# A change to a kernel

A Trainium2 kernel in Tile. Each change is traced through the code before it is run; then its result is given, and at the end why.

## The inputs

From the reference program:

~~~python
kernel_name = 'mk_conv_attn_hybrid_d4_conv_nchw96_c501c8'
~~~

The reference program's inputs, by name, type and shape:

~~~text
x: float32 [4, 96, 64, 64]
L0_conv_norm1_g: float32 [96]
L0_conv_norm1_b: float32 [96]
L0_conv_in_proj_w: float32 [384, 96]
L0_conv_in_proj_b: float32 [384]
L0_conv_conv_w: float32 [192, 1, 3, 3]
L0_conv_conv_b: float32 [192]
L0_conv_x_proj_w: float32 [4, 38, 192]
L0_conv_dt_projs_w: float32 [4, 192, 6]
L0_conv_dt_projs_b: float32 [4, 192]
L0_conv_A_logs: float32 [4, 192, 16]
L0_conv_Ds: float32 [4, 192]
L0_conv_out_norm_g: float32 [192]
L0_conv_out_norm_b: float32 [192]
L0_conv_out_proj_w: float32 [96, 192]
L0_conv_out_proj_b: float32 [96]
L0_conv_norm2_g: float32 [96]
L0_conv_norm2_b: float32 [96]
L0_conv_mlp_w1: float32 [384, 96]
L0_conv_mlp_b1: float32 [384]
L0_conv_mlp_w2: float32 [96, 384]
L0_conv_mlp_b2: float32 [96]
L1_conv_in_proj_w: float32 [192, 96]
L1_conv_conv_w: float32 [96, 1, 3, 3]
L1_conv_conv_b: float32 [96]
L1_conv_x_proj_w: float32 [2, 8, 96]
L1_conv_dt_proj_w: float32 [2, 96, 6]
L1_conv_dt_proj_b: float32 [2, 96]
L1_conv_A_logs: float32 [192, 1]
L1_conv_Ds: float32 [192]
L1_conv_out_norm_w: float32 [96]
L1_conv_out_norm_b: float32 [96]
L1_conv_out_proj_w: float32 [96, 96]
L1_conv_scale_w: float32 [1, 96, 1, 1]
L2_attn_w1: float32 [192, 96]
L2_attn_bn1_gamma: float32 [192]
L2_attn_bn1_beta: float32 [192]
L2_attn_bn1_mean: float32 [192]
L2_attn_bn1_var: float32 [192]
L2_attn_r: float32 [192, 192]
L2_attn_i: float32 [192, 192]
L2_attn_rb: float32 [192]
L2_attn_ib: float32 [192]
L2_attn_w2: float32 [96, 192]
L2_attn_bn2_gamma: float32 [96]
L2_attn_bn2_beta: float32 [96]
L2_attn_bn2_mean: float32 [96]
L2_attn_bn2_var: float32 [96]
L2_ffn_W1: float32 [384, 96]
L2_ffn_b1: float32 [384]
L2_ffn_W2: float32 [96, 384]
L2_ffn_b2: float32 [96]
L3_attn_Wqkv: float32 [96, 288]
L3_attn_bqkv: float32 [288]
L3_attn_Wff: float32 [96, 96]
L3_attn_bff: float32 [96]
L3_ffn_W1: float32 [384, 96]
L3_ffn_b1: float32 [384]
L3_ffn_W2: float32 [96, 384]
L3_ffn_b2: float32 [96]
~~~

## The kernel

This version passes the check below. Parts that the changes do not touch are left out, as marked.

~~~python
from collections import deque
from contextlib import ExitStack
import numpy as np
import concourse.bass as bass
import concourse.tile as tile
from concourse import mybir
from concourse.masks import make_identity
from concourse._compat import with_exitstack
F32 = mybir.dt.float32
F16 = mybir.dt.float16
E5M2 = mybir.dt.float8e5
AF = mybir.ActivationFunctionType
ALU = mybir.AluOpType
PSUM = bass.MemoryType.PSUM
DRAM = bass.MemoryType.DRAM
B, C, HH, WW = 4, 96, 64, 64
L = HH * WW
DI = 192
NS = 16
CH = 512
NCH = L // CH
EPS = 1e-5
DIRS = (0, 1, 3, 2)
POOL_OUT = (5, 10, 10, 10)
RATE = (1.0, 1.0, 1.0, 1.0)
_VECS = [
    ("g1", 1), ("b1", 1), ("bi01", 1), ("bi2", 1), ("bz01", 1), ("bz2", 1),
    ("cw01", 9), ("cw2", 9), ("cb01", 1), ("cb2", 1), ("dtb01", 4), ("dtb2", 4), ("A", 96),
    ("D01", 4), ("D2", 4), ("og01", 1), ("ob01", 1), ("ob2", 1), ("opb", 1), ("g2", 1), ("b2", 1),
    ("mb1", 3), ("mb2", 1),
    ("l1cw", 9), ("l1cb", 1), ("l1dtb", 2), ("l1A", 2), ("l1D", 2), ("l1ob", 1), ("l1sc", 1),
    ("bn2", 4), ("f2b1", 3), ("f3b1", 3), ("f2b2", 1), ("f3b2", 1), ("bff", 1),
]
_COL, _n = {}, 0
for _name, _w in _VECS:
    _COL[_name] = (_n, _w)
    _n += _w
NVEC = _n
@with_exitstack
def tile_hybrid(ctx: ExitStack, tc: tile.TileContext, I: dict, out: bass.AP):
    nc = tc.nc
    spent = dict(pe=0.0, act=0.0, dve=0.0)
    def size(ap):
        return int(np.prod(ap.shape[1:]))
    def mm(o, lhsT, rhs, **kw):
        spent["pe"] += size(rhs) * (1.7e-3 if rhs.dtype == F32 else 0.43e-3)
        nc.tensor.matmul(o, lhsT=lhsT, rhs=rhs, **kw)
    dve = nc.vector
    pool = nc.gpsimd
    dma = nc.sync.dma_start
    def pools(*specs):
        st = ExitStack()
        got = [st.enter_context(tc.tile_pool(**s)) for s in specs]
        return st, got
    def sb(name, bufs=1, side=None):
        return dict(name=name, bufs=bufs, reuse_waits="tile", **(dict(side=side) if side else {}))
    def right(name, bufs=1):
        return sb(name, bufs, "right")
    def psum(name, bufs):
        return dict(name=name, bufs=bufs, space=PSUM)
    table = [None]
    def act(o, i, func, **kw):
        if func in (AF.Exp, AF.Ln):
            if table[0] != "ln exp":
                nc.scalar.preload_act_table_set("natural_log_exp_and_others")
            table[0] = "ln exp"
        elif func in (AF.Silu, AF.Gelu, AF.Softplus):
            if table[0] != func:
                spent["act"] += 2.6
            table[0] = func
        spent["act"] += 0.25 + size(o) * 0.86e-3
        nc.scalar.activation(o, i, func, **kw)
    def copy(o, i):
        spent["act"] += 0.15 + size(o) * 0.86e-3
        nc.scalar.copy(o, i)
    def rsqrt(o, i):
        rows = o.shape[0]
        act(o, i, AF.Ln, bias=eps[0:rows])
        act(o, o, AF.Exp, scale=-0.5)
    ctx.enter_context(tc.manual_schedule())
    const = ctx.enter_context(tc.tile_pool(name="const", bufs=1))
    dram = ctx.enter_context(tc.tile_pool(name="dram", bufs=1, space=DRAM))
    put_off = []
    def later(fn, us=0.7):
        spent["dve"] += us
        put_off.append(fn)
    def flush():
        for fn in put_off:
            fn()
        put_off.clear()
    class Now:
        ps = None
        width = 1
        held = 0
    def bank(name):
        return Now.ps.tile([128, 512], F32, tag="c", name=name)
    def run(tasks, w, ahead=1, ready=None):
        groups = [tasks[i : i + w] for i in range(0, len(tasks), w)]
        loaded = 0
        def load(upto):
            nonlocal loaded
            while loaded < min(upto, len(groups)) and (ready is None or ready(loaded)):
                for t in groups[loaded]:
                    next(t)
                loaded += 1
        def idle():
            for _ in range(3):
                load(ahead)
                yield
        load(ahead)
        yield from idle()
        for i, live in enumerate(groups):
            if loaded <= i:
                while loaded <= i:
                    load(i + 1)
                    yield
                yield from idle()
            while live:
                load(i + 1 + ahead)
                live = [t for t in live if next(t, live) is not live]
                if live:
                    yield
    def cvec(shape, name):
        return const.tile(shape, F32, name=name)
    vec = cvec([128, NVEC], "vec")
    dma(vec, I["vec"])
    def V(name, rows=slice(0, 128), j=0, n=1):
        c, w = _COL[name]
        assert j + n <= w
        return vec[rows, c + j : c + j + n]
    rC, lo64, hi64 = slice(0, C), slice(0, 64), slice(64, 128)
    eps = cvec([128, 1], "eps")
    dve.memset(eps, EPS)
    zero = cvec([128, 1], "zero")
    dve.memset(zero, 0.0)
    idup = cvec([128, 32], "idup")
    cen = cvec([C, C], "cen")
    dma(cen, I["c_cen"])
    avg = cvec([C, C], "avg")
    dma(avg, I["c_avg"])
    win = cvec([C, 2 * DI], "win")
    fold = cvec([128, 7], "fold")
    negA = cvec([128, 96], "negA")
    l1A = cvec([128, 2], "l1A")
    dsum = cvec([128, 3], "dsum")
    m1 = cvec([C, 384], "m1")
    og_a = cvec([128, DI], "og_a")
    og_b = cvec([128, DI], "og_b")
    l1w = cvec([C, 2, C], "l1w")
    l1cen = cvec([C, 3, C], "l1cen")
    w1 = cvec([C + 1, DI], "w1")
    w2 = cvec([C, 2, C], "w2")
    bn2 = cvec([C, 2], "bn2")
    dg_d = dram.tile([128, 2, 9, 128], F32, name="dg_d")
    l1dg_d = dram.tile([C, 9, C], F32, name="l1dg_d")
    fq = {}
    def setup():
        st, (wk, ps) = pools(right("set"), psum("setp", 1))
        ident = wk.tile([128, 128], F32, name="ident")
        make_identity(nc, ident)
        for q in range(4):
            h = slice(32 * q, 32 * q + 32)
            dve.tensor_copy(idup[h], ident[h, h])
        wraw = wk.tile([C, 2 * DI], F32, name="wraw")
        dma(wraw, I["w_inT"])
        pool.tensor_scalar(win, wraw, V("g1", rC), None, ALU.mult)
        m1raw = wk.tile([C, 384], F32, name="m1raw")
        dma(m1raw, I["mlp1T"])
        pool.tensor_scalar(m1, m1raw, V("g2", rC), None, ALU.mult)
        pf = ps.tile([128, 8], F32, name="pf")
        mm(pf[:, 0:1], lhsT=wraw[:, 0:128], rhs=V("b1", rC), start=True, stop=True)
        mm(pf[:, 2:3], lhsT=wraw[:, 192:320], rhs=V("b1", rC), start=True, stop=True)
        for h in (lo64, hi64):
            mm(pf[h, 1:2], lhsT=wraw[:, 128:192], rhs=V("b1", rC), start=True, stop=True)
            mm(pf[h, 3:4], lhsT=wraw[:, 320:384], rhs=V("b1", rC), start=True, stop=True)
        for f in range(3):
            mm(pf[:, 4 + f : 5 + f], lhsT=m1raw[:, f * 128 : f * 128 + 128], rhs=V("b2", rC), start=True, stop=True)
        for j, v in enumerate((V("bi01"), V("bi2"), V("bz01"), V("bz2"))):
            dve.tensor_add(fold[:, j : j + 1], pf[:, j : j + 1], v)
        dve.tensor_add(fold[:, 4:7], pf[:, 4:7], V("mb1", n=3))
        dgs = wk.tile([128, 2, 9, 128], F32, name="dgs")
        for t in range(9):
            pool.tensor_scalar(dgs[:, 0, t, :], ident, V("cw01", j=t), None, ALU.mult)
            pool.tensor_scalar(dgs[:, 1, t, :], ident, V("cw2", j=t), None, ALU.mult)
        dma(dg_d, dgs)
        l1dg = wk.tile([C, 9, C], F32, name="l1dg")
        for t in range(9):
            pool.tensor_scalar(l1dg[:, t, :], ident[rC, rC], V("l1cw", rC, t), None, ALU.mult)
        dma(l1dg_d, l1dg)
        act(negA, V("A", n=96), AF.Exp)
        dve.tensor_scalar_mul(negA, negA, -1.0)
        act(l1A, V("l1A", n=2), AF.Exp)
        dve.tensor_scalar_mul(l1A, l1A, -1.0)
        dve.reduce_sum(dsum[:, 0:1], V("D01", n=4), axis=mybir.AxisListType.X)
        dve.reduce_sum(dsum[:, 1:2], V("D2", n=4), axis=mybir.AxisListType.X)
        dve.reduce_sum(dsum[rC, 2:3], V("l1D", rC, n=2), axis=mybir.AxisListType.X)
        row = wk.tile([128, DI], F32, name="row")
        dma(row, I["og"].partition_broadcast(128))
        cena = wk.tile([128, 2, DI], F32, name="cena")
        dma(cena, I["c_cen192"])
        pool.tensor_mul(og_a, cena[:, 0], row)
        pool.tensor_mul(og_b, cena[:, 1], row)
        for k in range(2):
            xpr = wk.tile([6, C], F32, name=f"xpr{k}")
            dma(xpr, I["l1_xp"][k, 0:6])
            dtr = wk.tile([6, C], F32, name=f"dtr{k}")
            dma(dtr, I["l1_dtw"][:, k])
            pw = ps.tile([128, 128], F32, name=f"pw{k}")
            mm(pw[rC, rC], lhsT=xpr, rhs=dtr, start=True, stop=True)
            dve.tensor_copy(l1w[:, k, :], pw[rC, rC])
        row1 = wk.tile([C, C], F32, name="row1")
        dma(row1, I["l1_og"].partition_broadcast(C))
        pool.tensor_scalar(l1cen[:, 0, :], cen, dsum[rC, 2:3], None, ALU.mult)
        pool.tensor_mul(l1cen[:, 1, :], cen, row1)
        pool.tensor_mul(l1cen[:, 2, :], l1cen[:, 0, :], row1)
        b1r = wk.tile([C + 1, 4, DI], F32, name="b1r")
        dma(b1r, I["bn1"].partition_broadcast(C + 1))
        dma(w1[rC], I["l2_w1T"])
        sc = wk.tile([C + 1, DI], F32, name="sc")
        rsqrt(sc, b1r[:, 3, :])
        dve.tensor_mul(sc, sc, b1r[:, 0, :])
        dve.tensor_mul(w1[rC], w1[rC], sc[rC])
        dve.tensor_mul(b1r[:, 2, :], b1r[:, 2, :], sc)
        dve.tensor_sub(w1[C : C + 1], b1r[C : C + 1, 1, :], b1r[C : C + 1, 2, :])
        b2r = wk.tile([C, 4, C], F32, name="b2r")
        dma(b2r, I["bn2"].partition_broadcast(C))
        dma(w2, I["l2_w2T"])
        sc2 = wk.tile([C, C], F32, name="sc2")
# ... lines 229 to 236 left out
        for lay in (2, 3):
            q1 = const.tile([C, 384], E5M2, name=f"q1_{lay}")
            q2 = const.tile([128, 3, C], E5M2, name=f"q2_{lay}")
            bf = const.tile([128, 4], F32, name=f"bf_{lay}")
            t1 = wk.tile([C, 384], F32, name=f"t1_{lay}")
            dma(t1, I[f"f{lay}_w1T"])
            dve.tensor_copy(q1, t1, saturate=False)
            t2 = wk.tile([128, 3, C], F32, name=f"t2_{lay}")
            dma(t2, I[f"f{lay}_w2T"])
            dve.tensor_copy(q2, t2, saturate=False)
            bq = wk.tile([128, 4], E5M2, name=f"bq_{lay}")
# ... lines 248 to 269 left out
    def halves(t):
        return [t[:, 0, :], t[:, 1, :]]
    def cols(c, n=512):
        return slice(c * 512, c * 512 + n)
    seqs = {}
    xh_ds, yin_ds = {}, {}
    def front(b, done):
        n = Now.width
        xh_d = xh_ds[b] = dram.tile([C, L], F32, name=f"xh_d{b}")
        yin_d = yin_ds[b] = dram.tile([DI, L], F32, name=f"yin_d{b}")
        st, (xp_,) = pools(right("xi"))
        xi01 = xp_.tile([128, L], F32, name="xi01")
        xi2 = xp_.tile([128, L // 2], F32, name="xi2")
        xw = xp_.tile([128, 2, 4, 80], F32, name="xw")
        dma(xw, I["xw"])
        dtw = xp_.tile([6, 4, DI], F32, name="dtw")
        dma(dtw, I["dtw"])
        st2, (fp, fl, fw) = pools(right("fp"), right("fl", 2 * n), right("fw", n))
        dg = fp.tile([128, 2, 9, 128], F32, name="dg")
        dma(dg, dg_d)
        xp01 = fp.tile([128, 66, 66], F32, name="xp01")
        xp2 = fp.tile([128, 34, 66], F32, name="xp2")
# ... lines 292 to 296 left out
        def project(m):
            x = fl.tile([C, 2, 512], F32, tag="x", name="x")
            dma(x, I["x"][b, :, m * 1024 : m * 1024 + 1024].rearrange("c (j f) -> c j f", j=2))
            yield
            xh = fw.tile([C, 2, 512], F32, tag="xh", name="xh")
            sq = fw.tile([C, 2, 512], F32, tag="sq", name="sq")
            rs = fw.tile([C, 2, 512], F32, tag="rs", name="rs")
# ... lines 304 to 329 left out
        def conv(two, m):
# ... lines 331 to 350 left out
            yo = fw.tile([128, 1024], F32, tag="xh", name="yo")
# ... lines 352 to 358 left out
        yield from run([project(m) for m in range(4)], n)
        yield from run([conv(0, m) for m in range(4)] + [conv(1, m) for m in range(2)], n)
        st2.close()
        st3, (xc_, pw) = pools(right("xc"), right("pw", n))
        xi2c = xc_.tile([128, L // 2], F32, name="xi2c")
# ... lines 364 to 368 left out
        def prepare(k, i):
            col = k % 2
            x2 = xi2c if col else xi2
            if i == 0:
                seqs[b, k] = (
                    dram.tile([DI, L], F32, name=f"dt_d{b}_{k}"),
                    dram.tile([DI, L], F32, name=f"u_d{b}_{k}"),
                    dram.tile([2, NS, L], F32, name=f"bc_d{b}_{k}"),
# ... lines 377 to 379 left out
            def chunk(ap, c, w):
                if not col:
                    return ap[:, c * 512 : c * 512 + 512]
                return ap.rearrange("p (h w) -> p w h", w=w)[:, 8 * c : 8 * c + 8, :]
            def like(ap):
                return ap.rearrange("p (w h) -> p w h", h=HH) if col else ap
            xd = pw.tile([80, 2, 512], F32, tag="xd", name="xd")
# ... lines 387 to 395 left out
            dt = pw.tile([128, 2, 512], F32, tag="dt", name="dt")
            u = pw.tile([128, 2, 512], F32, tag="u", name="u")
# ... lines 398 to 404 left out
            dt2 = pw.tile([128, 512], F32, tag="dt2", name="dt2")
            u2 = pw.tile([128, 512], F32, tag="u2", name="u2")
# ... lines 407 to 418 left out
        yield from run([prepare(k, i) for k in DIRS for i in range(4)], n)
# ... lines 420 to 423 left out
    def scan(pls, advance, need, last_pass):
# ... lines 425 to 427 left out
        tiles = [(ci, g, d) for ci, g in trios for d in range(3)]
        states, seq, bbs, ccs, hs, ws, py, y = {}, {}, {}, {}, {}, {}, {}, {}
        def start(ci):
            _, k, step = chunks[ci]
            return (NCH - 1 - step if k >= 2 else step) * CH
        def load_y(b):
            y_ds[b] = dram.tile([DI, L], F32, name=f"y_d{b}")
            y01 = yp.tile([128, L], F32, tag="y01", name="y01")
            y2 = yp.tile([128, L // 2], F32, tag="y2", name="y2")
            dma(y01, yin_ds[b][0:128])
            for h, s in enumerate((lo64, hi64)):
                dma(
                    y2[s].rearrange("c (a f) -> c a f", f=256),
                    yin_ds[b][128:192].rearrange("c (a p f) -> c p a f", p=2, f=256)[:, h],
                )
            y[b] = y01, y2
        def load_seq(ci):
# ... lines 445 to 449 left out
            if step == 0:
                states[b, k] = ck.tile([128, 24], F32, tag="state", name="state")
            got = []
            for q, tag in enumerate(("dt", "u")):
                t = ck.tile([128, 6, CH], F32, tag=tag, name=tag)
# ... lines 455 to 459 left out
        def load_bc(t, q):
            if t >= len(trios):
                return
            ci, g = trios[t]
            lo = start(ci)
            a = (ck3 if q == 0 else ck).tile([128, CH], F32, tag="bc"[q], name="bc"[q] * 2)
            src = seqs[chunks[ci][0:2]][2][q, 4 * g : 4 * g + 4, lo : lo + CH]
            for r in range(4):
                dma(a[32 * r : 32 * r + 32], src[r : r + 1].partition_broadcast(32))
            (bbs, ccs)[q][t] = a[:, None, :].to_broadcast([128, 2, CH])
        def flat(ap):
            return ap.rearrange("p a l -> p (a l)")
        def decay(i):
# ... lines 473 to 477 left out
            h = hs[i] = ph.tile([128, 2, CH], F32, tag="h", name="h")
# ... lines 479 to 486 left out
        def input_of(i):
            if i >= len(tiles):
                return
            ci, g, d = tiles[i]
            w = ws[i] = wk.tile([128, 2, CH], F32, tag="w", name="w")
            pool.tensor_mul(w, seq[ci][1][:, 2 * d : 2 * d + 2], bbs[i // 3])
        def sums(i):
# ... lines 494 to 496 left out
            if g == 0 and d == 1:
                py[ci] = [
                    ps.tile([128, 512], F32, tag="py01", name="py01"),
                    ps.tile([128, 256], F32, tag="py2", name="py2"),
# ... lines 501 to 586 left out
    def tail(b, stats):
        n = Now.width
        x1_d = x1_ds[b] = dram.tile([C, L], F32, name=f"x1_d{b}")
        xh_d, y_d = xh_ds[b], y_ds[b]
        st, (wp, ld, wk) = pools(right("tw"), right("tl", 2 * n), right("tk", n))
        wo = wp.tile([128, 2, C], F32, name="wo")
        dma(wo, I["out_projT"])
        m2 = wp.tile([128, 3, C], F32, name="m2")
        dma(m2, I["mlp2T"])
        cenr = wp.tile([128, 2, DI], F32, name="cenr")
        dma(cenr, I["c_cen192"])
        avg192 = wp.tile([128, 128], F32, name="avg192")
        dma(avg192, I["c_avg192"])
        def gate(p, r, z, off):
            dve.tensor_mul(p, p, r)
            dve.scalar_tensor_tensor(z, p, off, z, ALU.add, ALU.mult)
        def centred(p, rows, ca, cb, a, bb):
            m = slice(0, 128) if rows == 0 else slice(128, 192)
            mm(p, lhsT=ca[:, m], rhs=a, start=True, stop=False)
            mm(p, lhsT=cb[:, m], rhs=bb, start=False, stop=True)
        def task(m):
            s = slice(m * 1024, m * 1024 + 1024)
            def two(ap):
                return ap.rearrange("c (j f) -> c j f", j=2)
            xh = ld.tile([C, 2, 512], F32, tag="xh", name="xh")
            dma(xh, two(xh_d[:, s]))
            ya = ld.tile([128, 2, 512], F32, tag="ya", name="ya")
            dma(ya, two(y_d[0:128, s]))
            yb = ld.tile([128, 512], F32, tag="yb", name="yb")
            for j, h in enumerate((lo64, hi64)):
                dma(yb[h], y_d[128:192, cols(2 * m + j)])
            x = ld.tile([C, 2, 512], F32, tag="x", name="x")
            dma(x, two(I["x"][b, :, s]))
            yield
            za = wk.tile([128, 2, 512], F32, tag="za", name="za")
            zb = wk.tile([128, 512], F32, tag="zb", name="zb")
# ... lines 623 to 631 left out
            sa = wk.tile([128, 2, 512], F32, tag="sa", name="sa")
            sbb = wk.tile([128, 512], F32, tag="sb", name="sbb")
# ... lines 634 to 645 left out
            rs = wk.tile([128, 2, 512], F32, tag="rs", name="rs")
# ... lines 647 to 663 left out
            xr = wk.tile([C, 2, 512], F32, tag="xr", name="xr", bufs=2 * n)
# ... lines 665 to 674 left out
            hn = wk.tile([C, 2, 512], F32, tag="hn", name="hn")
            yield from ln(halves(xr), halves(hn), halves(sa[rC]), halves(rs[rC]))
            hid = wk.tile([128, 2, 3, 512], F32, tag="hid", name="hid")
# ... lines 678 to 687 left out
                def close(p=p, j=j):
                    dve.scalar_tensor_tensor(xr[:, j], p[rC], V("mb2", rC), xr[:, j], ALU.add, ALU.add)
                    dve.bn_stats(stats[:, 2 * m + j, :], xr[:, j])
# ... lines 691 to 694 left out
        def ready(grp):
            return all((b, 2 * m + j) in y_there for m in order[grp * n : grp * n + n] for j in range(2))
        yield from run([task(m) for m in order], n, ready=ready)
        st.close()
    def l1(b, stats, xa):
        n = Now.width
        x1_d = x1_ds[b]
        t_d = t_ds[b] = dram.tile([C, L], F32, name=f"t_d{b}")
        z_d = dram.tile([C, L], F32, name=f"z_d{b}")
        st, (wp,) = pools(right("l1"))
        w_in = wp.tile([C, DI], F32, name="w_in")
        dma(w_in, I["l1_inT"])
        w_out = wp.tile([C, C], F32, name="w_out")
        dma(w_out, I["l1_outT"])
        xpw = wp.tile([C, 2, 2], F32, name="xpw")
        dma(xpw, I["l1_bcT"])
        gavg = wp.tile([C, C], F32, name="gavg")
        dma(gavg, I["c_gavg"])
        bcw = wp.tile([C, 2, 2, C], F32, name="bcw")
        u = wp.tile([C, L], F32, name="u")
        y0 = wp.tile([C, L], F32, name="y0")
        gm = wp.tile([C, 6], F32, name="gm")
        mv = wp.tile([C, 2], F32, name="mv")
# ... lines 718 to 726 left out
            def means():
                dve.tensor_copy(gm[:, 0:1], p[rC, 0:1])
                dve.tensor_sub(gm[:, 1:2], mv[:, 0:1], gm[:, 0:1])
                dve.tensor_mul(gm[:, 1:2], gm[:, 1:2], gm[:, 1:2])
                dve.tensor_add(gm[:, 2:3], gm[:, 1:2], mv[:, 1:2])
# ... lines 732 to 736 left out
            def scale():
                dve.tensor_mul(gm[:, 4:5], gm[:, 0:1], gm[:, 3:4])
                dve.tensor_scalar_mul(gm[:, 4:5], gm[:, 4:5], -1.0)
# ... lines 740 to 742 left out
        def two(ap):
            return ap.rearrange("c (j f) -> c j f", j=2)
        st2, (xp_, ld, wk) = pools(right("l1x"), right("l1l", 2 * n), right("l1k", n))
        dg = xp_.tile([C, 9, C], F32, name="dg")
        dma(dg, l1dg_d)
        xp = xp_.tile([C, 66, 66], F32, name="xp")
# ... lines 749 to 751 left out
        def project(m):
            s = slice(m * 1024, m * 1024 + 1024)
            x = ld.tile([C, 2, 512], F32, tag="x", name="x")
            dma(x, two(x1_d[:, s]))
            yield
            xn = wk.tile([C, 2, 512], F32, tag="xn", name="xn")
# ... lines 758 to 764 left out
            z = wk.tile([C, 2, 512], F32, tag="z", name="z")
# ... lines 766 to 790 left out
        yield from run([project(m) for m in range(4)], n)
        yield from run([conv(m) for m in range(4)], n)
# ... lines 793 to 795 left out
        def states(k, m, order, w):
            dt = wk.tile([C, 2, 512], F32, tag="dt", name="dt")
            da = wk.tile([C, 2, 512], F32, tag="da", name="da")
# ... lines 799 to 812 left out
            def go(j):
                dve.tensor_tensor_scan(w[:, j, r], da[:, j, r], pB[j][:, r], carry.get(k, 0.0), ALU.mult, ALU.add)
                carry[k] = keep[:, j : j + 1]
                dve.tensor_copy(keep[:, j : j + 1], w[:, j, last : last + 1])
            keep = wk.tile([C, 2], F32, tag="keep", name="keep", bufs=2 * n)
# ... lines 818 to 825 left out
        def forward(m):
            yield
            w = two(y0[:, m * 1024 : m * 1024 + 1024])
            yield from states(0, m, (0, 1), w)
            yield
        def backward(m):
            s = slice(m * 1024, m * 1024 + 1024)
            z = ld.tile([C, 2, 512], F32, tag="z", name="z")
            dma(z, two(z_d[:, s]))
            x = ld.tile([C, 2, 512], F32, tag="x", name="x")
            dma(x, two(x1_d[:, s]))
            yield
            w = wk.tile([C, 2, 512], F32, tag="w", name="w")
# ... lines 839 to 842 left out
            def centred(p, ca, cd, j):
                mm(p, lhsT=ca, rhs=y[:, j], start=True, stop=False)
                mm(p, lhsT=cd, rhs=u[:, cols(2 * m + j)], start=False, stop=True)
# ... lines 846 to 859 left out
                def gate(p=p[rC], j=j):
                    dve.tensor_mul(p, p, rs[:, j])
                    dve.scalar_tensor_tensor(w[:, j], p, V("l1ob", rC), z[:, j], ALU.add, ALU.mult)
# ... lines 863 to 875 left out
        yield from run([forward(m) for m in range(4)], n)
        yield from run([backward(m) for m in (3, 2, 1, 0)], n)
        st3.close()
        st.close()
    def transform(b, xa, f_d):
        n = Now.width
        st, (wp, wk) = pools(right("l2w"), right("l2k", 2 * n))
        rij = wp.tile([128, 1, DI], F32, name="rij")
        dma(rij[lo64, 0, :], I["l2_rd"].partition_broadcast(64))
        dma(rij[hi64, 0, :], I["l2_id"].partition_broadcast(64))
        mf1 = wp.tile([128, 128], F32, name="mf1")
        dma(mf1, I["c_mf1"])
        def task(q2):
            yield
            hs = [wk.tile([128, 8, DI], F32, tag="hs", name="hs") for _ in range(2)]
            for m in range(4):
                for i in range(2):
# ... lines 893 to 897 left out
                    later(
                        lambda p=p, i=i, m=m: dve.scalar_tensor_tensor(
                            hs[i][:, 2 * m : 2 * m + 2, :],
                            p[:, 0 : 2 * DI].rearrange("p (j c) -> p j c", c=DI), 0.0,
                            rij.to_broadcast([128, 2, DI]), ALU.max, ALU.mult,
                        )
                    )
                yield
            fo = [wk.tile([128, 8, DI], F32, tag="fo", name="fo") for _ in range(2)]
# ... lines 907 to 916 left out
        yield from run([task(q2) for q2 in range(4)], n)
        st.close()
    def middle(b, f_d, g_d):
        n = Now.width
        st, (wp, ld, wk) = pools(right("mw"), right("ml", 4 * n), right("mk", 2 * n))
        sel = wp.tile([2, 128], F32, name="sel")
        dma(sel, I["c_sel"])
        rib = wp.tile([2, 2, DI], F32, name="rib")
        for j in range(2):
            dma(rib[:, j, :], I["l2_rib"])
        def task(k):
            ks = slice(4 * k, 4 * k + 4)
            w = ld.tile([128, 2, 4, 128], F32, tag="w", name="w")
            dma(w[:, 0], I["c_wf"][:, ks])
            dma(w[:, 1], I["c_wi"][:, ks])
            a = ld.tile([128, 4, DI], F32, tag="a", name="a")
            dma(a, f_d[ks].rearrange("k r n c -> (r n) k c"))
            yield
            g = wk.tile([128, 4, DI], F32, tag="g", name="g")
            for j in range(2):
                p = bank("px")
                o = p[:, 0 : 2 * DI]
                mm(o, lhsT=sel, rhs=rib.rearrange("p j c -> p (j c)"), start=True, stop=False)
                for e in range(2):
                    mm(
                        p[:, e * DI : (e + 1) * DI], lhsT=w[:, 0, 2 * j + e], rhs=a[:, 2 * j + e],
                        start=False, stop=(e == 1),
                    )
                act(g[:, 2 * j : 2 * j + 2], o.rearrange("p (j c) -> p j c", c=DI), AF.Relu)
            yield
            o = wk.tile([128, 4, DI], F32, tag="o", name="o")
            for j in range(2):
                p = bank("py")
                for e in range(2):
                    mm(
                        p[:, e * DI : (e + 1) * DI], lhsT=w[:, 1, 2 * j + e], rhs=g[:, 2 * j + e],
                        start=True, stop=True,
                    )
                copy(o[:, 2 * j : 2 * j + 2], p[:, 0 : 2 * DI].rearrange("p (j c) -> p j c", c=DI))
            yield
            for ri, h in enumerate((lo64, hi64)):
                dma(g_d[ri, ks].rearrange("k n c -> n k c"), o[h])
        yield from run([task(k) for k in range(16)], n, 3)
        st.close()
    def mlp(lay, t, o, sq, rs, wk, n):
        q1, q2, bf = fq[lay]
        xq = wk.tile([C, 2, 512], E5M2, tag="xq", name="xq")
        yield from ln(halves(t), halves(xq), halves(sq), halves(rs))
        hq = wk.tile([128, 2, 3, 512], E5M2, tag="hq", name="hq")
        for f in range(3):
            h1 = wk.tile([128, 2, 512], F16, tag="h1", name="h1", bufs=2 * n)
            for j in range(2):
                p = bank("ph")
                mm(p, lhsT=q1[:, f * 128 : f * 128 + 128], rhs=xq[:, j], start=True, stop=True)
                copy(h1[:, j], p)
            act(h1, h1, AF.Relu, bias=bf[:, f : f + 1])
            pool.tensor_copy(hq[:, :, f], h1, saturate=False)
            yield
        o1 = wk.tile([C, 2, 512], F16, tag="o1", name="o1")
        for j in range(2):
            p = bank("po")
            for f in range(3):
                mm(p[rC], lhsT=q2[:, f, :], rhs=hq[:, j, f], start=(f == 0), stop=(f == 2))
            copy(o1[:, j], p[rC])
        act(o1, o1, AF.Identity, bias=bf[rC, 3:4])
        pool.tensor_add(o, t, o1)
        yield
    def back(b, g_d):
        n = Now.width
        t_d = t_ds[b]
        t2_d = dram.tile([C, L], F32, name=f"t2_d{b}")
        st, (wp,) = pools(right("bw"))
        xa = wp.tile([C + 1, L], F32, name="xa2")
        dma(xa[C : C + 1], I["c_ones"])
        wqkv = wp.tile([C + 1, 3 * C], F32, name="wqkv")
        dma(wqkv, I["l3_wqkv"])
        wqT = wp.tile([C, C + 1], F32, name="wqT")
        dma(wqT, I["l3_wqT"])
        wff = wp.tile([C, C], F32, name="wff")
        dma(wff, I["l3_wff"])
        mask = wp.tile([C, C], F32, name="mask")
        dma(mask, I["c_mask"])
        kv = wp.tile([C, C], F32, name="kv")
        att = wp.tile([C + 1, C], F32, name="att")
        prj = wp.tile([C, C], F32, name="prj")
        def two(ap):
            return ap.rearrange("c (j f) -> c j f", j=2)
        st2, (yp,) = pools(right("by"))
        ys = [yp.tile([C, L], F32, name=f"y{j}") for j in range(2)]
        st3, (gp, cp) = pools(right("bg", 2 * n), right("bc"))
        mi2 = cp.tile([128, 64], F32, name="mi2")
        dma(mi2, I["c_mi2"])
        def inverse(q2):
            gt = gp.tile([128, 16, DI], F32, tag="gt", name="gt")
            dma(gt, g_d[:, :, q2 * 16 : q2 * 16 + 16, :].rearrange("r k n c -> (r k) n c"))
            yield
            for i in range(2):
                q = 2 * q2 + i
                for j in range(2):
                    p = bank("py")
                    for m in range(8):
                        mm(
                            p[rC, m * 64 : m * 64 + 64],
                            lhsT=gt[:, 8 * i + m, j * C : (j + 1) * C], rhs=mi2, start=True, stop=True,
                        )
                    copy(
                        ys[j].rearrange("p (a n) -> p a n", n=64)[:, :, q * 8 : q * 8 + 8],
                        p[rC].rearrange("p (n a) -> p a n", a=64),
                    )
                yield
        yield from run([inverse(q2) for q2 in range(4)], n)
        st3.close()
        st4, (ld, wk) = pools(right("bl", 2 * n), right("bk", n))
        def first(m):
            s = slice(m * 1024, m * 1024 + 1024)
            t = ld.tile([C, 2, 512], F32, tag="t", name="t")
            dma(t, two(t_d[:, s]))
            yield
            sq = wk.tile([C, 2, 512], F32, tag="sq", name="sq")
            rs = wk.tile([C, 2, 512], F32, tag="rs", name="rs")
            for j in range(2):
                p = bank("po")
                for e in range(2):
                    mm(p[rC], lhsT=w2[:, e, :], rhs=ys[e][:, cols(2 * m + j)], start=(e == 0), stop=(e == 1))
                later(
                    lambda p=p, j=j: dve.scalar_tensor_tensor(
                        t[:, j], p[rC], bn2[:, 0:1], t[:, j], ALU.add, ALU.add
                    )
                )
            yield
            yield from mlp(2, t, t, sq, rs, wk, n)
            dma(two(t2_d[:, s]), t)
            yield from ln(halves(t), [xa[rC, cols(2 * m + j)] for j in range(2)], halves(sq), halves(rs))
            skv = wk.tile([128, 8, 2 * C], F32, tag="skv", name="skv")
            for e in range(2):
                for j in range(2):
                    p = bank("pkv")
                    for i in range(2):
                        blk = 8 * m + 4 * j + 2 * e + i
                        mm(
                            p[:, i * 2 * C : (i + 1) * 2 * C], lhsT=xa[:, blk * 128 : blk * 128 + 128],
                            rhs=wqkv[:, C : 3 * C], start=True, stop=True,
                        )
                    i0 = 4 * j + 2 * e
                    copy(skv[:, i0 : i0 + 2, :], p[:, 0 : 4 * C].rearrange("p (j c) -> p j c", c=2 * C))
                yield
            p = bank("pk")
            for i in range(8):
                mm(p[rC, rC], lhsT=skv[:, i, C : 2 * C], rhs=skv[:, i, 0:C], start=(i == 0), stop=(i == 7))
            if m == 0:
                later(lambda: dve.tensor_copy(kv, p[rC, rC]))
            else:
                later(lambda: dve.tensor_add(kv, kv, p[rC, rC]))
            yield
        def attend():
            yield
            later(lambda: dve.tensor_mul(kv, kv, mask))
            yield
            p = bank("pp")
            mm(p[rC, rC], lhsT=kv, rhs=wff, start=True, stop=True)
            copy(prj, p[rC, rC])
            yield
            p = bank("pa")
            mm(p[0 : C + 1, rC], lhsT=wqT, rhs=prj, start=True, stop=True)
            copy(att, p[0 : C + 1, rC])
            yield
        def second(m):
            s = slice(m * 1024, m * 1024 + 1024)
            t = ld.tile([C, 2, 512], F32, tag="t", name="t")
            dma(t, two(t2_d[:, s]))
            yield
            sq = wk.tile([C, 2, 512], F32, tag="sq", name="sq")
            rs = wk.tile([C, 2, 512], F32, tag="rs", name="rs")
            for j in range(2):
                p = bank("pt")
                mm(p[rC], lhsT=att, rhs=xa[:, cols(2 * m + j)], start=True, stop=True)
                later(
                    lambda p=p, j=j: dve.scalar_tensor_tensor(
                        t[:, j], p[rC], V("bff", rC), t[:, j], ALU.add, ALU.add
                    )
                )
            yield
            yield from mlp(3, t, t, sq, rs, wk, n)
            dma(two(out[b, :, s]), t)
        yield from run([first(m) for m in range(4)], n)
        yield from run([attend()], n)
        yield from run([second(m) for m in range(4)], n)
        st4.close()
        st2.close()
        st.close()
    def rest(b):
        st, (xp,) = pools(right("xa"))
        stats = xp.tile([C, 8, 6], F32, name="stats")
        xa = xp.tile([C + 1, L], F32, name="xa")
        dma(xa[C : C + 1], I["c_ones"])
        f_d = dram.tile([64, 2, 64, DI], F32, name=f"f_d{b}")
        g_d = dram.tile([2, 64, 64, DI], F32, name=f"g_d{b}")
        yield from tail(b, stats)
        yield from l1(b, stats, xa)
        yield from transform(b, xa, f_d)
        st.close()
        yield from middle(b, f_d, g_d)
        yield from back(b, g_d)
    stream = deque()
    there = set()
    def step():
        for e in spent:
            spent[e] = 0.0
        while stream:
            if next(stream[0], stream) is not stream:
                slot = 3.3 + spent["dve"]
                return max(1.0, (1.6 + spent["act"]) / slot, (1.4 + spent["pe"]) / slot)
            stream.popleft()
        return 0.0
    setup()
    for b in range(B):
        stream.append(front(b, lambda k, i, b=b: there.add((b, k, i))))
    st, (Now.ps,) = pools(psum("pro", 8))
    Now.width = 3
    while (0, DIRS[0], 0) not in there:
        step()
        flush()
    Now.width = 1
    st.close()
    st, pls = pools(
        sb("sc", 2), sb("sc3", 3), sb("sw", 6), sb("sy"), psum("sh", 2), psum("sp", 1), psum("oth", 2)
    )
    Now.ps = pls.pop()
    credit = [0.0]
    def advance(b):
        credit[0] += RATE[b]
        while credit[0] > 0.0:
            credit[0] -= step() or 1.0
    def need(*chunk):
        while chunk not in there:
            step()
            flush()
    scan(pls, advance, need, lambda b: stream.append(rest(b)))
    while Now.held:
        step()
        flush()
    st.close()
    st, (Now.ps,) = pools(psum("epi", 8))
    Now.width = 2
    while step():
        flush()
    flush()
    st.close()
def _constants():
    f = np.float32
    n = np.arange(64)
    def rot(theta, sign):
        c, s = np.cos(theta), sign * np.sin(theta)
        return np.concatenate([np.concatenate([c, s], 1), np.concatenate([-s, c], 1)], 0)
    t64 = 2 * np.pi * (np.outer(n, n) % 64) / 64
    mf1 = rot(t64, -1) / 8
    wf = np.empty((128, 64, 128))
    wi = np.empty((128, 64, 128))
    for k1 in range(64):
        th = 2 * np.pi * (np.outer(n, k1 + 64 * n) % 4096) / 4096
        wf[:, k1] = rot(th, -1) / 8
        wi[:, k1] = rot(th.T, 1) / 8
    mi2 = rot(t64, 1)[:, 0:64] / 8
    sel = np.repeat(np.eye(2), 64, axis=1)
    mask = np.kron(np.eye(6), np.full((16, 16), 0.25))
    gavg = np.kron(np.eye(32), np.full((3, 3), 1 / 3))
    avg = np.full((C, C), 1 / C)
    c192 = np.eye(DI) - 1 / DI
    cen192 = np.stack([c192[0:128], np.concatenate([c192[128:], c192[128:]])], axis=1)
    got = dict(
        c_mf1=mf1, c_wf=wf, c_wi=wi, c_mi2=mi2, c_sel=sel, c_mask=mask, c_gavg=gavg,
        c_avg=avg, c_cen=np.eye(C) - avg, c_cen192=cen192, c_avg192=np.full((128, 128), 1 / DI),
        c_ones=np.ones((1, L)),
    )
    return {k: np.ascontiguousarray(v, dtype=f) for k, v in got.items()}
def _layout(a):
    vec = np.zeros((128, NVEC), np.float32)
    def put(name, v, rows=(0,)):
        c, w = _COL[name]
        v = np.asarray(v).reshape(-1, w)
        for row in rows:
            vec[row : row + v.shape[0], c : c + w] = v
    both = (0, 64)
    p = {k[8:]: np.asarray(v) for k, v in a.items() if k.startswith("L0_conv_")}
    put("g1", p["norm1_g"]); put("b1", p["norm1_b"])
    bi = p["in_proj_b"]
    put("bi01", bi[0:128]); put("bi2", bi[128:192], both)
    put("bz01", bi[192:320]); put("bz2", bi[320:384], both)
    cw = p["conv_w"].reshape(DI, 9)
    put("cw01", cw[0:128]); put("cw2", cw[128:192], both)
    put("cb01", p["conv_b"][0:128]); put("cb2", p["conv_b"][128:192], both)
    db = p["dt_projs_b"].T
    put("dtb01", db[0:128]); put("dtb2", db[128:192], both)
    put("A", p["A_logs"].reshape(4, 6, 32, 4, 4).transpose(4, 2, 0, 3, 1).reshape(128, 96))
    put("D01", p["Ds"].T[0:128]); put("D2", p["Ds"].T[128:192], both)
    put("og01", p["out_norm_g"][0:128]); put("ob01", p["out_norm_b"][0:128]); put("ob2", p["out_norm_b"][128:192], both)
    put("opb", p["out_proj_b"]); put("g2", p["norm2_g"]); put("b2", p["norm2_b"])
    put("mb1", p["mlp_b1"].reshape(3, 128).T); put("mb2", p["mlp_b2"])
    q = {k[8:]: np.asarray(v) for k, v in a.items() if k.startswith("L1_conv_")}
    put("l1cw", q["conv_w"].reshape(C, 9)); put("l1cb", q["conv_b"])
    put("l1dtb", q["dt_proj_b"].T); put("l1A", q["A_logs"].reshape(2, C).T); put("l1D", q["Ds"].reshape(2, C).T)
    put("l1ob", q["out_norm_b"]); put("l1sc", q["scale_w"].reshape(C))
    for lay in (2, 3):
        put(f"f{lay}b1", np.asarray(a[f"L{lay}_ffn_b1"]).reshape(3, 128).T)
        put(f"f{lay}b2", np.asarray(a[f"L{lay}_ffn_b2"]))
    put("bff", np.asarray(a["L3_attn_bff"]))
    r = {k[8:]: np.asarray(v) for k, v in a.items() if k.startswith("L2_attn_")}
    bn = {j: np.stack([r[f"bn{j}_" + n] for n in ("gamma", "beta", "mean", "var")]) for j in (1, 2)}
    put("bn2", bn[2].T)
    xp = p["x_proj_w"]
    xw = np.zeros((4, 80, DI), np.float32)
    xw[:, 0:6] = xp[:, 0:6]
    xw[:, 32:48] = xp[:, 6:22]
    xw[:, 64:80] = xp[:, 22:38]
    xw = xw.transpose(2, 0, 1)
    xw = np.stack([xw[0:128], np.concatenate([xw[128:], xw[128:]])], axis=1)
    wo = p["out_proj_w"].T
    wo = np.stack([wo[0:128], np.concatenate([wo[128:], wo[128:]])], axis=1)
    wqkv = np.concatenate([np.asarray(a["L3_attn_Wqkv"]), np.asarray(a["L3_attn_bqkv"])[None]])
    d = dict(
        vec=vec, x=np.asarray(a["x"]).reshape(B, C, L),
        w_inT=p["in_proj_w"].T, xw=xw, dtw=p["dt_projs_w"].transpose(2, 0, 1),
        og=p["out_norm_g"], out_projT=wo, mlp1T=p["mlp_w1"].T,
        mlp2T=p["mlp_w2"].T.reshape(3, 128, C).transpose(1, 0, 2),
        l1_inT=q["in_proj_w"].T, l1_outT=q["out_proj_w"].T, l1_og=q["out_norm_w"],
        l1_xp=q["x_proj_w"], l1_bcT=q["x_proj_w"][:, 6:8].transpose(2, 0, 1),
        l1_dtw=q["dt_proj_w"].transpose(2, 0, 1),
        l2_w1T=r["w1"].T, l2_w2T=r["w2"].T.reshape(2, C, C).transpose(1, 0, 2), bn1=bn[1], bn2=bn[2],
        l2_rd=np.diagonal(r["r"]), l2_id=np.diagonal(r["i"]), l2_rib=np.stack([r["rb"], r["ib"]]),
        l3_wqkv=wqkv, l3_wqT=wqkv[:, 0:C].T, l3_wff=np.asarray(a["L3_attn_Wff"]),
    )
    for lay in (2, 3):
        d[f"f{lay}_w1T"] = np.asarray(a[f"L{lay}_ffn_W1"]).T
        d[f"f{lay}_w2T"] = np.asarray(a[f"L{lay}_ffn_W2"]).T.reshape(3, 128, C).transpose(1, 0, 2)
    d = {k: np.ascontiguousarray(v) for k, v in d.items()}
    d.update(_constants())
    return d
def kernel(**inputs):
    import concourse.bacc as _bacc
    from concourse.bass_utils import run_bass_kernel_spmd as _run
    nc = _bacc.Bacc("TRN2", target_bir_lowering=False, num_devices=1)
    arrays, aps = {}, {}
    for name, v in _layout(inputs).items():
        arrays[f"in_{name}"] = v
        aps[name] = nc.dram_tensor(f"in_{name}", v.shape, mybir.dt.from_np(v.dtype), kind="ExternalInput").ap()
    out = nc.dram_tensor("out_0", (B, C, L), F32, kind="ExternalOutput").ap()
    with tile.TileContext(nc) as tc:
        tile_hybrid(tc, aps, out)
    r = _run(nc, [arrays], core_ids=[0])
    return r.results[0]["out_0"].reshape(B, C, HH, WW)
~~~

## The check

Each version is built for the chip and then run in the instruction-level simulator with its race detector on. The run must end, and the outputs must be finite and agree with the reference within bounds. A version can fail by a data race, a semaphore race, a deadlock, NaN or inf, wrong values, a read of memory that it has not written, or a refusal by the build. The simulator fills memory that was never written with NaN and refuses most reads of bytes that still belong to an earlier tile. Tile gives a tile its slot at its first write; tiles of one tag take their slots in the order in which the code first writes them, while other ready work may be reordered; a deadlock over slots is found when the kernel is built. The race detector takes semaphore waits and drains, with what follows from them, as order. Queue order serves between TensorE's matmuls and transposes, except in the row-tile case below; on another engine it does not order a compute instruction's write after an earlier compute instruction's read, whatever the distance. It also counts as data races, when nothing orders them, two engines on one PSUM bank and 32-partition quadrant, reads included; two matmuls from different row tiles of one tiling mode into one bank and quadrant; and two Pool instructions in which different Q7 cores both read or both write the same 16 partitions, the cores being counted from each operand's start partition. A wait on an engine's compute instruction covers its earlier compute instructions. Most reads of SBUF or PSUM bytes last written under another tensor's name are refused, padding included.

## Change 1, to the kernel above

~~~diff
--- before.py
+++ after.py
@@ -22,7 +22,7 @@
 EPS = 1e-5
 DIRS = (0, 1, 3, 2)
 POOL_OUT = (5, 10, 10, 10)
-RATE = (1.0, 1.0, 1.0, 1.0)
+RATE = (1.15, 1.15, 1.15, 1.15)
 _VECS = [
     ("g1", 1), ("b1", 1), ("bi01", 1), ("bi2", 1), ("bz01", 1), ("bz2", 1),
     ("cw01", 9), ("cw2", 9), ("cb01", 1), ("cb2", 1), ("dtb01", 4), ("dtb2", 4), ("A", 96),
@@ -1124,8 +1124,8 @@
             spent[e] = 0.0
         while stream:
             if next(stream[0], stream) is not stream:
-                slot = 3.3 + spent["dve"]
-                return max(1.0, (1.6 + spent["act"]) / slot, (1.4 + spent["pe"]) / slot)
+                slot = 3.1 + spent["dve"]
+                return max(1.0, (1.9 + spent["act"]) / slot, (1.0 + spent["pe"]) / slot)
             stream.popleft()
         return 0.0
     setup()
~~~

### Trace

1. Inventory.
 - Hunk 1: `RATE` goes from 1.0 to 1.15 for each of the four batches. It is read only in `credit[0] += RATE[b]`.
 - Hunk 2: `slot` goes from 3.3 to 3.1, the ScalarE constant from 1.6 to 1.9, the TensorE constant from 1.4 to 1.0. Only the float returned by `step()` changes.
 - No shape, operand, pool, tag or buffer count is edited. What moves is where background work from `front` and `rest` is emitted among the `scan` instructions.

2. How the cost steers emission. `advance` runs `credit[0] += RATE[b]`, then `while credit[0] > 0.0: credit[0] -= step() or 1.0`. `step()` returns `max(1.0, ...)`, so at least 1.0 while the stream lives, and `or 1.0` covers the empty stream.

3. Old arithmetic. Credit enters at 0 or below, rises to at most 1.0, and one step takes away at least 1.0. The loop therefore makes at most one trip per `advance`.

4. New arithmetic. First trip: 0 + 1.15 = 1.15; a step of cost 1.0 leaves 0.15, which is positive, so a second step runs in the same call. With all costs 1.0 the credit then goes -0.85, -0.70, -0.55, -0.40, -0.25, -0.10; the next call starts at 1.05, leaves 0.05 and doubles again. About one call in seven makes two trips. Costs are 1.0 whenever ScalarE spend is at most 3.1 - 1.9 = 1.2 and TensorE spend at most 2.1 (more with DVE spend), which includes idle and light steps. Heavier steps lower the rate, but doubles recur over a long scan.

5. Does anything need one step per flush? `later` appends to `put_off`, and only `flush()` emits it. `need`, the prologue, the held loop and the epilogue each pair one `step()` with one `flush()`. The loop in `advance` has no flush between two trips. Where `scan` flushes is left out, but it cannot be inside that printed loop.

6. Data effect. `attend` does `later(lambda: dve.tensor_mul(kv, kv, mask))`, yields, then emits `mm(p[rC, rC], lhsT=kv, ...)`. If a double lands on this pair, the matmul is traced before the mask multiply and takes unmasked `kv`. In `transform`, the last `m` step defers writes of `hs`; part of the code that uses it is left out. So deferral assumes a flush at each yield.

7. Space effect. During scan `Now.ps` is `psum("oth", 2)`, and all `bank` tiles share tag "c": two slots. In `first`, one step fills two "po" banks, both read only by deferred `scalar_tensor_tensor`. In `second`, two "pt" banks likewise. In `transform`, each `m` step loops `for i in range(2)` with a deferred read of `p`; the allocation line is left out.

8. Are two slots enough on a double trip? Step one takes both slots, and their last readers sit in `put_off`. If step two asks for a third bank, its first matmul must wait for a release that depends on a DVE read not yet emitted. Emission is under `tc.manual_schedule()`, so the written order stands: the matmul comes first and its slot is freed only by an instruction behind it. Under the old rate the flush came between, so the read preceded the third bank.

9. Could the other engine's queue save it? The slot is granted at the first write in order, and a tile with an access still ahead cannot be released. That wait has no earlier instruction to satisfy it, which is a slot deadlock at build. The Trainium skill does not say in what order the slots of one tag are granted.

10. Is a hit likely? The streams for three batches' `rest` and for the later `front` parts run under scan, with many steps that use both banks. Doubles fall at shifting positions, so missing every such pair is improbable. The exact positions depend on left-out bodies of `prepare`, `tail` and `states`.

11. Remaining places. SBUF is unaffected: right-side pools open and close in the same stream order. Early exhaustion of the stream is covered by `or 1.0`. `need` still forces missing chunks and flushes.

12. Weighing. The finding is the second trip without a flush. It is met at build as a wait over the two "c" slots; were that to be resolved, a consumer ahead of its deferred producer would give wrong values or an unwritten read. The forecast is a deadlock, with wrong values as the second choice.

Verdict before the run: it deadlocks (chance of passing: 14 in 100).

### Result

The version deadlocked.

~~~text
DeadlockException: Deadlock detected!
Tile w_13516 (needed by I-13517, InstTensorTensor from kernel.py::492) is waiting for a slot of tag 'w' (without tag= or offset=, a tile's tag is its name) of pool 'sw' (bufs=6); all of that tag's slots are held by w_13353, w_13367, w_13388, w_13418, w_13441, w_13468.
Tile pcen_13462 (needed by I-13463, InstMatmult from kernel.py::47) is waiting for a slot of tag 'c' of pool 'oth' (bufs=2); all of that tag's slots are held by po_13455, po_13458.
Tile cc_13561 (needed by I-13562, InstDMACopy from kernel.py::468) is waiting for a slot of tag 'c' of pool 'sc' (bufs=2); all of that tag's slots are held by cc_13403, cc_13487.
If the tiles on a line above must be live at the same time, raise bufs= for their tag or give some of them another tag.
  line 1263, in kernel: with tile.TileContext(nc) as tc:
~~~

## Trying a fix

Steps 5, 7 and 8 found it. `po_13455` and `po_13458` hold both slots of tag `c` in `oth`; `pcen_13462`, first written by I-13463, asks for a third. The waits for `w_13516` and `cc_13561` carry later numbers. The repair must flush between two trips in `advance`.

~~~diff
--- before.py
+++ after.py
@@ -1148,4 +1148,6 @@
         while credit[0] > 0.0:
             credit[0] -= step() or 1.0
+            if credit[0] > 0.0:
+                flush()
     def need(*chunk):
         while chunk not in there:
~~~

The deferred DVE reads of both banks are now written before a second step asks for another, as `need` already arranges. A call with one trip is unchanged, and both rate and cost changes stay. The risk is that `scan`, partly left out, has deferred work of its own pending, which the new flush would write earlier; the shifted interleaving could also expose another slot wait. Both look less likely than a pass. Chance of passing: 86 in 100.

The patched version passed the check.

The pass confirms that a flush between two trips removes the deadlock, and that any work pending from `scan` at those points bears being written early; it does not show what held the reads up. It was not run on a chip. "must flush between two trips" is too strong: one trip per call would also serve. The patch cures the fault and keeps both hunks; on a double trip the deferred reads come earlier in VectorE's order.

## Why change 1 failed

A slot is freed only after its tile's last reader, which is Tile's rule, so a step that asks for a bank while both slots are held waits for readers that may still be in `put_off`. That wait cannot end if those readers, once written, wait in turn, directly or through work ahead of them, for that step's matmul. `RATE` 1.0 with a cost of at least 1.0 allowed one trip per call, which protected these lines. The late reads probably close the ring themselves: in `first`, for one, the deferred `scalar_tensor_tensor` also writes `t`, which the next step's `pcen` matmul, written ahead of it, reads.

On a chip. The build stops while the instructions are being ordered, so no program exists and nothing reaches a chip.

The trace in hindsight. Step 9 concludes too fast. A wait for a read written later on another engine is not by itself a deadlock: `w_13468` and `cc_13487`, numbered after `pcen_13462`, already hold slots, so later tiles had been placed. The reads were held up as well, and the step does not show by what. Steps 4, 5 and 8 decided the forecast. Steps 5 and 10 rested on left-out lines of `scan` and of the stages, and step 8's reading of `tc.manual_schedule()` was partly a guess. Step 11 calls SBUF unaffected after looking only at the right-side pools, yet the message also lists waits in the SBUF pools `sw` and `sc`. Whether the hazard in step 6, the matmul on unmasked `kv`, was met is not shown, as the build stopped before any run. The patched version can still take two steps in one `advance`, but it flushes between them, which closes that hazard inside the loop too.

To carry over. When a pacing constant changes in a kernel that defers the readers of PSUM banks, work out whether the credit loop can now take two steps between flushes, and count the banks those steps open against `bufs`.
